# A change to a kernel

A Trainium2 kernel in Tile. Each change is traced through the code before it is run; then its result is given, and at the end why.

## The inputs

From the reference program:

~~~python
kernel_name = 'mk_conv_seq_d4_conv_nchw512_2cd87b'
~~~

The reference program's inputs, by name, type and shape:

~~~text
x: float32 [4, 512, 32, 32]
L0_conv_Wp: float32 [1536, 512]
L0_conv_bp: float32 [1536]
L0_conv_Wo: float32 [512, 512]
L0_conv_bo: float32 [512]
L1_conv_wq: float32 [64, 512]
L1_conv_bq: float32 [64]
L1_conv_wk: float32 [64, 512]
L1_conv_bk: float32 [64]
L1_conv_wv: float32 [512, 512]
L1_conv_bv: float32 [512]
L1_conv_gamma: float32 [1]
L2_conv_norm_w: float32 [512]
L2_conv_w_qkv: float32 [1536, 512]
L2_conv_b_qkv: float32 [1536]
L2_conv_w_proj: float32 [512, 512]
L2_conv_b_proj: float32 [512]
L3_conv_norm_w: float32 [512]
L3_conv_norm_b: float32 [512]
L3_conv_qkv_w: float32 [1536, 512]
L3_conv_qkv_b: float32 [1536]
L3_conv_proj_w: float32 [512, 512]
L3_conv_proj_b: float32 [512]
~~~

## The kernel

This version passes the check below. Parts that the changes do not touch are left out, as marked.

~~~python
import itertools
from contextlib import ExitStack
import numpy as np
import concourse.bacc as bacc
import concourse.bass as bass
import concourse.tile as tile
from concourse import mybir
from concourse._compat import with_exitstack
from concourse.bass_utils import run_bass_kernel_spmd
from concourse.masks import make_identity
F32 = mybir.dt.float32
AF = mybir.ActivationFunctionType
ALU = mybir.AluOpType
AX = mybir.AxisListType
P = 128
B = 4
C = 512
S = 1024
NC = C // P
NT = S // P
TB = 512
NTB = S // TB
QT = TB // P
M = 64
# ... lines 25 to 37 left out
COL = {}
for _name, _n in COLS:
    COL[_name] = sum(n for _, n in COLS[: len(COL)])
NCOLS = sum(n for _, n in COLS)
@with_exitstack
def general_path(ctx: ExitStack, tc: tile.TileContext, d: dict, out: bass.AP):
    nc = tc.nc
    const = ctx.enter_context(tc.tile_pool(name="const", bufs=1))
    xpool = ctx.enter_context(tc.tile_pool(name="xpool", bufs=1))
    wpool = ctx.enter_context(tc.tile_pool(name="wpool", bufs=1))
    work = ctx.enter_context(tc.tile_pool(name="work", bufs=1))
    small = ctx.enter_context(tc.tile_pool(name="small", bufs=4))
# ... lines 50 to 53 left out
    def acc_tile():
        return ps_acc.tile([P, TB], F32, tag="acc", name="acc")
    def load_wqkv(src, split=False):
        t = wpool.tile([P, NC, 3 * C], F32, tag="wqkv", name="wqkv")
# ... lines 58 to 63 left out
        t = wpool.tile([P, NC, C], F32, tag="wo", name="wo")
        nc.sync.dma_start(t, src.rearrange("(c p) o -> p c o", p=P))
        return t
    xs = [xpool.tile([P, NC, S], F32, tag=f"x{b}", name=f"x{b}") for b in range(B)]
    xin = d["x"].rearrange("b (c p) s -> b p c s", p=P)
    xout = out.rearrange("b (c p) s -> b p c s", p=P)
    cols = const.tile([P, NCOLS], F32, name="cols")
    nc.sync.dma_start(cols, d["cols"])
    wqkv, wview = load_wqkv(d["wqkv0"], split=True)
# ... lines 73 to 75 left out
    wo = load_wo(d["wo0"])
    for b in range(1, B):
        nc.sync.dma_start(xs[b], xin[b])
    wqk1 = work.tile([P, NC, 2 * M], F32, tag="xn", bufs=2, name="wqk1")
    nc.sync.dma_start(wqk1, d["wqk1"].rearrange("(c p) o -> p c o", p=P))
    wv1 = work.tile([P, NC, C], F32, tag="xn", bufs=2, name="wv1")
# ... lines 82 to 104 left out
    def col(name, c, p0=0, p1=P):
        return cols[p0:p1, COL[name] + c : COL[name] + c + 1]
    def project_qkv(wqkv, bias, scale, src):
        q = work.tile([P, NC, S], F32, tag="q", name="q")
        k = work.tile([P, NC, S], F32, tag="k", name="k")
        v = work.tile([P, NT, C], F32, tag="v", name="v")
        for tb in range(NTB):
            xb = src(tb)
            for o in range(2 * NC):
                ps = acc_tile()
                for c in range(NC):
                    nc.tensor.matmul(
                        ps, lhsT=wqkv[:, c, bass.ts(o, P)], rhs=xb[:, c, :],
                        start=(c == 0), stop=(c == NC - 1),
                    )
                if o < NC:
                    nc.vector.tensor_scalar(
                        q[:, o, bass.ts(tb, TB)], ps, col(bias, o), scale, ALU.add, ALU.mult
                    )
                else:
                    nc.scalar.activation(
                        k[:, o - NC, bass.ts(tb, TB)], ps, AF.Identity, bias=col(bias, o)
                    )
            for t in range(QT):
                ps = acc_tile()
                for c in range(NC):
                    nc.tensor.matmul(
                        ps, lhsT=xb[:, c, bass.ts(t, P)], rhs=wqkv[:, c, 2 * C : 3 * C],
                        start=(c == 0), stop=(c == NC - 1),
                    )
                if t % 2:
                    nc.scalar.copy(v[:, tb * QT + t, :], ps)
                else:
                    nc.vector.tensor_copy(v[:, tb * QT + t, :], ps)
        return q, k, v
    def attention(b, q, k, v, heads, bias, wo, bo, hooks, last):
        hd = C // heads
# ... lines 142 to 150 left out
        def scores(i):
            qb, h, t = items[i]
            chunks, p0, p1 = head_rows(h)
# ... lines 154 to 171 left out
        def transposes(i):
            qb, h, t = items[i]
            if t == 0:
                pts[qb, h] = [
                    work.tile([P, NT // 2, TB], F32, tag="pt", bufs=3, name="pt") for _ in range(2)
                ]
            pr = probs.pop(i)
            for half in range(2):
# ... lines 180 to 182 left out
                dst = pts[qb, h][half][:, :, bass.ts(t, P)]
# ... lines 184 to 187 left out
        def values(qb, h):
            pt = pts.pop((qb, h))
            if h == 0:
                ots[qb] = work.tile([P, NC, TB], F32, tag="ot", name="ot")
            chunks, p0, p1 = head_rows(h)
            for c in chunks:
# ... lines 194 to 201 left out
                nc.scalar.activation(
                    ots[qb][p0:p1, c, :], ps[p0:p1, :], AF.Identity,
                    bias=col(bias, 2 * NC + c, p0, p1),
                )
        def project_out(qb):
            ot = ots.pop(qb)
            for o in range(NC):
# ... lines 209 to 214 left out
                xv = x[:, o, bass.ts(qb, TB)]
# ... lines 216 to 235 left out
    def attention_layer(wqkv, wo, bias, bo, heads, norm=None, after_qkv=None, last=False):
        scale = float(C // heads) ** -0.5
        steps = NTB * heads * QT
        ready = {}
        def normed(b, tb):
            ready[b, tb] = norm(b, tb)
# ... lines 242 to 244 left out
        for b in range(B):
            if norm is None:
                src = lambda tb: xs[b][:, :, bass.ts(tb, TB)]
            else:
                src = lambda tb: ready.pop((b, tb))
            q, k, v = project_qkv(wqkv, bias, scale, src)
            hooks = {}
# ... lines 252 to 258 left out
    wqkv = load_wqkv(d["wqkv2"])
    wo = load_wo(d["wo2"])
    bv1 = work.tile([P, C], F32, tag="pr", bufs=2, name="bv1")
    nc.sync.dma_start(bv1, d["bv1"].partition_broadcast(P))
    def softplus(z, e, u, l):
        nc.vector.scalar_tensor_tensor(e, z, -1.0, z, ALU.mult, ALU.min)
        nc.scalar.activation(e, e, AF.Exp)
        nc.vector.tensor_scalar(u, e, 1.0, None, ALU.add)
        nc.scalar.activation(l, u, AF.Ln)
        nc.vector.scalar_tensor_tensor(u, u, 1.0, e, ALU.subtract, ALU.subtract)
        nc.vector.tensor_tensor(l, l, u, ALU.subtract)
        nc.vector.scalar_tensor_tensor(z, z, 0.0, l, ALU.max, ALU.add)
    def linear_attention(b):
# ... lines 272 to 274 left out
        for tb in range(NTB):
# ... lines 276 to 285 left out
        ps = acc_tile()
# ... lines 287 to 310 left out
        kv = work.tile([M, C], F32, tag="pt", bufs=3, name="kv")
        ps = acc_tile()
# ... lines 313 to 318 left out
        ps = acc_tile()
# ... lines 320 to 324 left out
        for tb in range(NTB):
# ... lines 326 to 328 left out
            rd = work.tile([M, TB], F32, tag="pt", bufs=3, name="rd")
            nc.vector.reciprocal(rd, ps[:M, :])
            nc.vector.tensor_tensor(qv, qv, rd, ALU.mult)
            for o in range(NC):
                ps = acc_tile()
                nc.tensor.matmul(ps, lhsT=kv[:, bass.ts(o, P)], rhs=qv, start=True, stop=True)
                xv = x[:, o, bass.ts(tb, TB)]
# ... lines 336 to 340 left out
    def layer_norm(b, tb):
        x = xs[b][:, :, bass.ts(tb, TB)]
        xn = work.tile([P, NC, TB], F32, tag="xn", bufs=2, name="ln")
# ... lines 344 to 356 left out
        nc.scalar.activation(rstd, var, AF.Sqrt, bias=eps, scale=1.0 / C)
# ... lines 358 to 363 left out
    wqkv3 = []
# ... lines 365 to 369 left out
    def group_norm(b, tb):
        x = xs[b]
        if tb == 0:
# ... lines 373 to 396 left out
            nc.vector.tensor_tensor(a, a, cols[:, COL["nw3"] : COL["nw3"] + NC], ALU.mult)
            nc.vector.tensor_tensor(sh, gm, a, ALU.mult)
            nc.vector.tensor_tensor(sh, cols[:, COL["nb3"] : COL["nb3"] + NC], sh, ALU.subtract)
            affine[b] = a, sh
        a, sh = affine[b]
        xn = work.tile([P, NC, TB], F32, tag="xn", bufs=2, name="gn")
        for c in range(NC):
            nc.vector.tensor_scalar(
                xn[:, c, :], x[:, c, bass.ts(tb, TB)], a[:, c : c + 1], sh[:, c : c + 1],
                ALU.mult, ALU.add,
            )
        return xn
    wo = load_wo(d["wo3"])
    attention_layer(wqkv3[0], wo, "bqkv3", "bo3", heads=4, norm=group_norm, last=True)
@with_exitstack
def plain_path(ctx: ExitStack, tc: tile.TileContext, d: dict, out: bass.AP, count):
    nc = tc.nc
    const = ctx.enter_context(tc.tile_pool(name="const", bufs=1))
    xpool = ctx.enter_context(tc.tile_pool(name="xpool", bufs=1))
    wpool = ctx.enter_context(tc.tile_pool(name="wpool", bufs=1))
    work = ctx.enter_context(tc.tile_pool(name="work", bufs=1))
    small = ctx.enter_context(tc.tile_pool(name="small", bufs=2))
# ... lines 419 to 421 left out
    def acc_tile():
        return ps_acc.tile([P, TB], F32, tag="acc", name="acc")
    def two_tile(name):
        return ps_sc.tile([P, 2, TB], F32, tag="sc", name=name)
    def row_tile(name):
        return work.tile([P, TB], F32, tag="row", bufs=3, name=name)
    def pt_tile(name):
# ... lines 429 to 434 stand in the diff
        t = wpool.tile([P, NC, 3 * C], F32, tag="wqkv", name="wqkv")
        nc.sync.dma_start(t, src.rearrange("(c p) o -> p c o", p=P))
        return t
    def load_wo(src):
# ... lines 439 to 448 stand in the diff
    wqkv0 = wpool.tile([P, NC, 3 * C], F32, tag="wqkv", name="wqkv")
    wview = d["wqkv0"].rearrange("(c p) o -> p c o", p=P)
    for c in range(NC):
        nc.sync.dma_start(xs[0][:, c, :TB], xin[0, :, c, :TB])
# ... lines 453 to 462 stand in the diff
    wv1 = chunks_tile("xn", "wv1", 2)
    nc.sync.dma_start(wv1, d["wv1"].rearrange("(c p) o -> p c o", p=P))
    block1 = chunks_tile("xn", "block1", 2)
    wqk1 = block1[:, 0, :].rearrange("p (c o) -> p c o", c=NC)
    nc.sync.dma_start(wqk1, d["wqk1"].rearrange("(c p) o -> p c o", p=P))
    feat = block1[:, 1:3, :].rearrange("p a s -> p (a s)")
    kv = block1[:, 3, :]
    bv1 = const.tile([P, C], F32, name="bv1")
    nc.sync.dma_start(bv1, d["bv1"].partition_broadcast(P))
# ... lines 472 to 474 left out
    nc.sync.dma_start(gamma, d["gamma"].partition_broadcast(P))
# ... lines 476 to 481 left out
    UNITS = B * NTB * (NC + 1 + NC)
# ... lines 483 to 494 left out
    def col(name, c, p0=0, p1=P):
        return cols[p0:p1, COL[name] + c : COL[name] + c + 1]
    def product(ps, lhs, rhs):
        for c in range(NC):
            nc.tensor.matmul(ps, lhsT=lhs(c), rhs=rhs(c), start=(c == 0), stop=(c == NC - 1))
    later, pieces = [], []
    def tick():
        for item in later:
            item[0] -= 1
        while later and later[0][0] <= 0:
            later.pop(0)[1]()
    def slot():
        tick()
        if pieces:
            pieces.pop(0)()
    def flush():
        while later:
# ... lines 512 to 584 stand in the diff
            ]
            for i, (f, o) in enumerate(order):
# ... lines 587 to 637 stand in the diff
        pair = hd < P
        x = xs[b]
        groups = NC // nk
        nsteps = NT if pair else NT // 2
        steps = [
            (qb, g, i) for qb in range(NTB) for g in range(groups) for i in range(nsteps)
        ]
        pts, accs, rds, outs, ots = {}, {}, {}, {}, {}
        half = lambda i: slice(i * P // 2, (i + 1) * P // 2)
        def scores(n):
            qb, g, i = steps[n]
            ps = two_tile("sc")
            if pair:
                for h, s in itertools.product(range(2), range(2)):
                    nc.tensor.matmul(
                        ps[half(h), s, :], lhsT=key(g, i)[half(s), half(h)],
                        rhs=q[half(s), g, bass.ts(qb, TB)], start=True, stop=True,
# ... lines 655 to 663 left out
            pt = pt_tile("pt")
            nc.scalar.activation(pt, ps, AF.Exp, scale=scale)
            pts[n] = pt
            if i == 1:
                accs[qb, g] = acc = sum_tile("sum")
                nc.vector.tensor_tensor(acc, pts[n - 1], pt, ALU.add)
            elif i > 1:
                acc = accs[qb, g]
                nc.vector.tensor_tensor(acc, acc, pt, ALU.add)
            if i == nsteps - 1 and not pair:
                nc.vector.tensor_tensor(acc[:, 0, :], acc[:, 0, :], acc[:, 1, :], ALU.add)
        def values(n):
            qb, g, i = steps[n]
            pt = pts.pop(n)
            if i == 0:
                outs[qb, g] = [acc_tile() for _ in range(2 if pair else nk)]
            if pair:
# ... lines 681 to 687 stand in the diff
                    if g == 0:
                        ots[qb] = chunks_tile("ot", "ot")
                    lower, upper = outs.pop((qb, g))
                    o = ots[qb][:, g, :]
                    nc.scalar.copy(o, lower)
                    nc.vector.tensor_tensor(o, o, upper, ALU.add)
                return
            for s in range(2):
                j = 2 * i + s
# ... lines 697 to 703 stand in the diff
            acc = accs.pop((qb, g))
            ps = acc_tile() if groups > 1 else two_tile("rowsum")[:, 0, :]
            if pair:
                upper = acc_tile()
                for s, r in itertools.product(range(2), range(2)):
                    nc.tensor.matmul(
                        (ps, upper)[r][half(s), :], lhsT=ones[half(r), :hd],
                        rhs=acc[half(r), s, :], start=True, stop=True,
                    )
                lower, ps = ps, row_tile("rs")
                nc.scalar.copy(ps, lower)
# ... lines 715 to 717 left out
            rd = rds[qb, g] = row_tile("rd")
            nc.vector.reciprocal(rd, ps)
            n = next(unit)
            nc.vector.tensor_reduce(tops[:, 0, n : n + 1], ps, AX.X, ALU.max)
            nc.vector.tensor_reduce(tops[:, 1, n : n + 1], rd, AX.X, ALU.max)
        def normalise(qb, g):
            rd = rds.pop((qb, g))
            if wo is None:
                for m, o in enumerate(outs.pop((qb, g))):
                    t = row_tile("t")
                    nc.vector.tensor_tensor(t, o, rd, ALU.mult)
                    xv = x[:, m, bass.ts(qb, TB)]
                    nc.vector.scalar_tensor_tensor(
                        xv, t, bo[:, m : m + 1], xv, ALU.add, ALU.add
                    )
            else:
                if g == 0 and not pair:
                    ots[qb] = chunks_tile("ot", "ot")
                for m, o in enumerate([ots[qb][:, g, :]] if pair else outs.pop((qb, g))):
# ... lines 737 to 743 stand in the diff
            ot = ots.pop(qb)
            for o in range(NC):
                ps = acc_tile()
                product(ps, lambda c: wo[:, c, bass.ts(o, P)], lambda c: ot[:, c, :])
                finish(qb, o, ps)
        def end_program(qb):
            ot = ots.pop(qb)
            two = [two_tile("out") for _ in range(NC // 2)]
            for o in range(NC):
                for c in range(NC - 1):
                    nc.tensor.matmul(
                        two[o // 2][:, o % 2, :], lhsT=wo[:, c, bass.ts(o, P)], rhs=ot[:, c, :],
# ... lines 756 to 758 left out
            for o in sorted(range(NC), key=lambda o: o % 2):
                ps = two[o // 2][:, o % 2, :]
                nc.tensor.matmul(
                    ps, lhsT=wo[:, NC - 1, bass.ts(o, P)], rhs=ot[:, NC - 1, :],
# ... lines 763 to 767 left out
        for m in range(0, len(steps) + 2, per):
# ... lines 769 to 771 left out
            for n in range(m, m + per):
                if n >= 2:
# ... lines 774 to 778 left out
                    tick()
                    if final and pair:
                        later.append([1, lambda qb=qb, g=g: (sum_rows(qb, g), normalise(qb, g))])
                    elif final:
                        normalise(qb, g)
                    if n - 2 == len(steps) - 1 and end is not None:
                        flush()
                        end_program(qb)
                    elif final and g == groups - 1 and wo is not None:
                        later.append([2 * per + 1, lambda qb=qb: project_out(qb)])
                if parts:
                    parts.pop(0)()
                if n in hooks:
                    parts.extend(hooks[n]())
        while parts:
            parts.pop(0)()
    def softplus(z, e, u, l):
        nc.vector.scalar_tensor_tensor(e, z, -1.0, z, ALU.mult, ALU.min)
        nc.scalar.activation(e, e, AF.Exp)
        nc.vector.tensor_scalar(u, e, 1.0, None, ALU.add)
        nc.scalar.activation(l, u, AF.Ln)
# ... lines 800 to 806 stand in the diff
        def features(tb):
            if tb == 0:
                t["ps"] = two_tile("feat")
            product(
                t["ps"][:, tb, :], lambda c: wqk1[:, c, :], lambda c: x[:, c, bass.ts(tb, TB)]
# ... lines 812 to 824 stand in the diff
        def transpose_x(i):
            ps = two_tile("xt")
            for s in range(2):
                for c in range(NC):
# ... lines 829 to 835 stand in the diff
                nc.scalar.copy(t["xt", i], ps)
        def transpose_keys():
            ps = two_tile("keys")[:, 0, :]
            for j in range(NT):
                nc.tensor.transpose(ps[:, bass.ts(j, M)], feat[M:, bass.ts(j, P)], ident[M:, M:])
            kf = row_tile("kf")
            nc.scalar.copy(kf, ps)
            t["kf"] = kf.rearrange("p (t m) -> p t m", m=M)
            part = t["part"] = small.tile([P, 2, M], F32, tag="kpart", bufs=1, name="kpart")
            nc.vector.tensor_reduce(
                part[:, 0, :], kf.rearrange("p (t m) -> p m t", m=M), AX.X, ALU.add
            )
            nc.vector.tensor_copy(part[:, 1, :], part[:, 0, :])
        def keys_times_x(i):
            if i == 0:
                t["kx"] = acc_tile()
            xt = t.pop(("xt", i))
            for s in range(2):
                nc.tensor.matmul(
                    t["kx"][s * M : (s + 1) * M, :], lhsT=t["kf"][:, 2 * i + s, :],
                    rhs=xt[:, s, :], start=(i == 0), stop=(i == NT // 2 - 1),
                )
            if i == NT // 2 - 1:
                kx = row_tile("kx")
                nc.scalar.copy(kx, t["kx"])
                t["kx"] = kx
        def sum_keys():
            ps = two_tile("ksum")[:, 0, :M]
            nc.tensor.matmul(
                ps, lhsT=t["part"].rearrange("p a m -> p (a m)"), rhs=ones[:, :M],
# ... lines 866 to 884 left out
        def transpose_kx():
            ps = two_tile("kxt")[:, 0, :]
            for c in range(NC):
                nc.tensor.transpose(ps[:, bass.ts(c, P)], t["kx"][:, bass.ts(c, P)], ident)
            halves = row_tile("kxh")
            nc.scalar.copy(halves, ps)
            h = halves.rearrange("p (c a m) -> p c a m", c=NC, m=M)
            kxt = t["kxt"] = row_tile("kxt").rearrange("p (c a m) -> p c a m", c=NC, m=M)
# ... lines 893 to 896 left out
        def keys_times_values():
            ps = two_tile("kv")[:, 0, :]
            product(
                ps, lambda c: t["kxt"][:, c].rearrange("p a m -> p (a m)"), lambda c: wv1[:, c, :]
            )
            nc.vector.scalar_tensor_tensor(kv, bv1, t["kcol"], ps, ALU.mult, ALU.add)
        def update(tb):
            ps = [two_tile("upd") for _ in range(NC // 2)]
            for o in range(NC):
                h = slice(o % 2 * M, (o % 2 + 1) * M)
                nc.tensor.matmul(
                    ps[o // 2][:, o % 2, :], lhsT=kv[h, bass.ts(o, P)],
                    rhs=feat[h, bass.ts(tb, TB)], start=True, stop=True,
                )
            for o in range(NC):
                xv = x[:, o, bass.ts(tb, TB)]
                nc.vector.scalar_tensor_tensor(
                    xv, ps[o // 2][:, o % 2, :], t["gate"][:, o : o + 1], xv, ALU.mult, ALU.add
                )
# ... lines 916 to 934 stand in the diff
        x = xs[b][:, :, bass.ts(tb, TB)]
        t = {}
        def add():
            s = t["s"] = row_tile("s")
            nc.vector.tensor_tensor(s, x[:, 0, :], x[:, 1, :], ALU.add)
            for c in range(2, NC):
                nc.vector.tensor_tensor(s, s, x[:, c, :], ALU.add)
        def center():
            xn = tiles[tb]
            t["ps"] = two_tile("lnsums")
            mean = t["ps"][:, 0, :]
            nc.tensor.matmul(mean, lhsT=ones, rhs=t["s"], start=True, stop=True)
            for c in range(NC):
                nc.vector.scalar_tensor_tensor(
                    xn[:, c, :], mean, -1.0 / C, x[:, c, :], ALU.mult, ALU.add
                )
            for c in range(NC):
                sq = row_tile("sq")
                nc.scalar.activation(sq, xn[:, c, :], AF.Square)
# ... lines 954 to 957 left out
        def scale():
            xn = tiles[tb]
            var = t["ps"][:, 1, :]
            nc.tensor.matmul(var, lhsT=ones, rhs=t["sq"], start=True, stop=True)
            rstd = row_tile("rstd")
            nc.scalar.activation(rstd, var, AF.Sqrt, bias=eps, scale=1.0 / C)
# ... lines 964 to 970 left out
    def group_norm(b, tb, xn):
# ... lines 972 to 981 left out
        def means():
            ps = two_tile("gmean")[:, 0, : 2 * NC]
# ... lines 984 to 986 left out
            gs = t["gs"] = small.tile([P, NC, 2], F32, tag="gs", bufs=1, name="gs")
            nc.vector.tensor_copy(gs.rearrange("p c s -> p (c s)"), ps)
            dm = t["dm"] = small.tile([P, NC], F32, tag="dm", bufs=1, name="dm")
            nc.vector.tensor_tensor(dm, mv[:, :, 0], gs[:, :, 0], ALU.subtract)
            nc.vector.tensor_tensor(dm, dm, dm, ALU.mult)
        def variances():
            gm, gv = t["gs"][:, :, 0], t["gs"][:, :, 1]
            ps = two_tile("gvar")[:, 0, :NC]
            nc.tensor.matmul(ps, lhsT=g, rhs=t["dm"], start=True, stop=True)
            a = small.tile([P, NC], F32, tag="ga", name="ga")
            sh = small.tile([P, NC], F32, tag="gb", name="gb")
            nc.vector.tensor_tensor(a, ps, gv, ALU.add)
            nc.scalar.activation(a, a, AF.Sqrt, bias=eps)
            nc.vector.reciprocal(a, a)
            nc.vector.tensor_tensor(a, a, cols[:, COL["nw3"] : COL["nw3"] + NC], ALU.mult)
            nc.vector.tensor_tensor(sh, gm, a, ALU.mult)
            nc.vector.tensor_tensor(sh, cols[:, COL["nb3"] : COL["nb3"] + NC], sh, ALU.subtract)
            affine[b] = a, sh
        def scale():
            a, sh = affine[b]
            for c in range(NC):
                nc.vector.tensor_scalar(
# ... lines 1009 to 1015 stand in the diff
        nc.vector.tensor_scalar(ok, tops.rearrange("p a n -> p (a n)"), LIMIT, None, ALU.is_le)
        row = const.tile([P, 1], F32, name="row")
        nc.vector.tensor_reduce(row, ok, AX.X, ALU.min)
        ps = acc_tile()
# ... lines 1020 to 1038 stand in the diff
                return [t[:, tb, :, :] for tb in range(NTB)]
            return [chunks_tile("xn", "ln", 2) for _ in range(NTB)]
        def fold(ps, left, right, o):
            product(ps, lambda c: w2[:, left + c, bass.ts(o, P)], lambda c: right[:, c, :])
        wk = w2[:, NC : 2 * NC, :]
        two = two_tile("g")
        gps = {o: two[:, o, :] for o in range(2)}
        for o in gps:
            fold(gps[o], 0, wk, o)
        xn = normed_tiles(0)
        norms = [layer_norm(0, tb, xn) for tb in range(NTB)]
        norms[0][0]()
        tick()
        norms[0][1]()
        rows = sum_tile("rows")[:1]
        def bias_row(i, part, w):
            ps = acc_tile()[:1, :]
            product(ps, lambda c: col("bqkv2", part + c), lambda c: w[:, c, :])
            nc.scalar.copy(rows[:, i, :], ps)
# ... lines 1058 to 1066 stand in the diff
            if ps is None:
                ps = acc_tile()
                fold(ps, 0, wk, o)
            nc.scalar.copy(gq[:, o, :], ps)
            if o not in gps:
                slot()
        hv = w2[:, :NC, :]
        for o in range(NC):
            ps = acc_tile()
            fold(ps, 2 * NC, wo2, o)
            nc.scalar.copy(hv[:, o, :], ps)
            slot()
            if o == 1:
                bias_row(1, 2 * NC, wo2)
        ps = acc_tile()
# ... lines 1082 to 1084 left out
                    ps[:, s * NC + o : s * NC + o + 1], lhsT=rows[:, s, bass.ts(o, P)],
                    rhs=ones[:1, :1], start=True, stop=True,
                )
        uq = const.tile([P, NC], F32, name="uq")
        nc.vector.tensor_copy(uq, ps[:, :NC])
        bo2 = const.tile([P, NC], F32, name="bo2")
        nc.vector.tensor_tensor(
# ... lines 1092 to 1104 stand in the diff
                lambda i, j, o: gq[:, 2 * j : 2 * j + 2, bass.ts(i * half + o, P)],
                normed(xn),
                lambda i, o: uq[:, i * half + o : i * half + o + 1],
                lambda i, tb, o: q[:, i * half + o, bass.ts(tb, TB)],
# ... lines 1109 to 1136 stand in the diff
                xn = after
        def group_normed(b, tb, ready):
            ready[tb] = chunks_tile("xn", "gn", 2)
            return group_norm(b, tb, ready[tb])
        ready = {0: first}
# ... lines 1142 to 1150 stand in the diff
                ready = {}
                for tb in range(NTB):
                    hooks[NT + tb * NT] = (
# ... lines 1154 to 1160 stand in the diff
def conv_seq(ctx: ExitStack, tc: tile.TileContext, d: dict, out: bass.AP):
    nc = tc.nc
    flag = ctx.enter_context(tc.tile_pool(name="flag", bufs=1))
    count = flag.tile([1, 1], mybir.dt.int32, name="count")
    plain_path(tc, d, out, count)
    good = nc.values_load(count, min_val=0, max_val=P)
    with tc.If(good < P):
        general_path(tc, d, out)
def kernel(**inputs):
    f = {n: np.asarray(a) for n, a in inputs.items()}
    t = lambda a: np.ascontiguousarray(a.T)
# ... lines 1172 to 1183 left out
    arrays = {
        "x": np.ascontiguousarray(f["x"].reshape(B, C, S)),
        "cols": t(np.concatenate(vectors).reshape(NCOLS, P)),
        "wqkv0": t(by_part(f["L0_conv_Wp"])),
        "wo0": t(f["L0_conv_Wo"]),
        "wqk1": t(np.concatenate([f["L1_conv_wq"], f["L1_conv_wk"]])),
        "wv1": t(f["L1_conv_wv"]),
        "bq1": np.ascontiguousarray(f["L1_conv_bq"].reshape(M, 1)),
        "bk1": np.ascontiguousarray(f["L1_conv_bk"]),
        "bv1": np.ascontiguousarray(f["L1_conv_bv"]),
        "gamma": np.ascontiguousarray(f["L1_conv_gamma"]),
        "wqkv2": t(f["L2_conv_w_qkv"]),
        "wo2": t(f["L2_conv_w_proj"]),
        "wqkv3": t(f["L3_conv_qkv_w"]),
        "wo3": t(f["L3_conv_proj_w"]),
        "bqk1": np.ascontiguousarray(
            np.concatenate([f["L1_conv_bq"], f["L1_conv_bk"]]).reshape(2 * M, 1)
# ... lines 1201 to 1206 stand in the diff
    d = {
        n: nc.dram_tensor(f"in_{n}", a.shape, mybir.dt.from_np(a.dtype), kind="ExternalInput").ap()
        for n, a in arrays.items()
    }
    out = nc.dram_tensor("out_0", (B, C, S), F32, kind="ExternalOutput").ap()
    with tile.TileContext(nc) as tc:
        conv_seq(tc, d, out)
    r = run_bass_kernel_spmd(nc, [{f"in_{n}": a for n, a in arrays.items()}], core_ids=[0])
    return np.asarray(r.results[0]["out_0"]).reshape(B, C, 32, 32)
~~~

## The check

Each version is built for the chip and then run in the instruction-level simulator with its race detector on. The run must end, and the outputs must be finite and agree with the reference within bounds. A version can fail by a data race, a semaphore race, a deadlock, NaN or inf, wrong values, a read of memory that it has not written, or a refusal by the build. The simulator fills memory that was never written with NaN and refuses most reads of bytes that still belong to an earlier tile. Tile gives a tile its slot at its first write; tiles of one tag take their slots in the order in which the code first writes them, while other ready work may be reordered; a deadlock over slots is found when the kernel is built. The race detector takes semaphore waits and drains, with what follows from them, as order. Queue order serves between TensorE's matmuls and transposes, except in the row-tile case below; on another engine it does not order a compute instruction's write after an earlier compute instruction's read, whatever the distance. It also counts as data races, when nothing orders them, two engines on one PSUM bank and 32-partition quadrant, reads included; two matmuls from different row tiles of one tiling mode into one bank and quadrant; and two Pool instructions in which different Q7 cores both read or both write the same 16 partitions, the cores being counted from each operand's start partition. A wait on an engine's compute instruction covers its earlier compute instructions. Most reads of SBUF or PSUM bytes last written under another tensor's name are refused, padding included.

## Change 1, to the kernel above

~~~diff
--- before.py
+++ after.py
@@ -429,6 +429,8 @@
         return work.tile([P, 2, TB], F32, tag="pt", bufs=4, name=name)
     def sum_tile(name):
         return work.tile([P, 2, TB], F32, tag="sum", bufs=2, name=name)
+    def v_tiles():
+        return [work.tile([P, 2, C], F32, tag=f"v{i}", name=f"v{i}") for i in range(NT // 2)]
     def chunks_tile(tag, name, bufs=1):
         return work.tile([P, NC, TB], F32, tag=tag, bufs=bufs, name=name)
     def load_wqkv(src):
@@ -439,10 +441,22 @@
         t = wpool.tile([P, NC, C], F32, tag="wo", name="wo")
         nc.sync.dma_start(t, src.rearrange("(c p) o -> p c o", p=P))
         return t
-    def load_bv(src):
-        t = wpool.tile([P, C], F32, tag="bv", name="bv")
-        nc.sync.dma_start(t, src.partition_broadcast(P))
-        return t
+    def load_bias(bv, wo, tiles):
+        w = wo.rearrange("(c p) i -> p c i", p=P)
+        row = row_tile("bv")
+        nc.sync.dma_start(row, bv.partition_broadcast(P))
+        for i, t in enumerate(tiles):
+            nc.sync.dma_start(t, w[:, 2 * i : 2 * i + 2, :])
+        return row, tiles
+    def values_bias(name, loaded):
+        row, tiles = loaded
+        bo = small.tile([P, NC], F32, tag=name, bufs=1, name=name)
+        for i, t in enumerate(tiles):
+            for s in range(2):
+                nc.gpsimd.tensor_tensor(t[:, s, :], t[:, s, :], row, ALU.mult)
+            nc.vector.tensor_reduce(bo[:, 2 * i : 2 * i + 2], t, AX.X, ALU.add)
+        nc.vector.tensor_tensor(bo, bo, cols[:, COL[name] : COL[name] + NC], ALU.add)
+        return bo
     xs = [xpool.tile([P, NC, S], F32, tag=f"x{b}", name=f"x{b}") for b in range(B)]
     xin = d["x"].rearrange("b (c p) s -> b p c s", p=P)
     xout = out.rearrange("b (c p) s -> b p c s", p=P)
@@ -453,10 +467,10 @@
         nc.sync.dma_start(wqkv0[:, c, :C], wview[:, c, :C])
     cols = const.tile([P, NCOLS], F32, name="cols")
     nc.sync.dma_start(cols, d["cols"])
-    for part in range(1, 3):
-        nc.sync.dma_start(wqkv0[:, :, bass.ts(part, C)], wview[:, :, bass.ts(part, C)])
-    bv0 = load_bv(d["bv0"])
+    nc.sync.dma_start(wqkv0[:, :, C : 2 * C], wview[:, :, C : 2 * C])
     nc.sync.dma_start(xs[0][:, :, TB:], xin[0, :, :, TB:])
+    nc.sync.dma_start(wqkv0[:, :, 2 * C :], wview[:, :, 2 * C :])
+    loaded0 = load_bias(d["bv0"], d["wo0n"], v_tiles()[:2])
     wo0 = load_wo(d["wo0"])
     for b in range(1, B):
         nc.sync.dma_start(xs[b], xin[b])
@@ -512,73 +526,99 @@
             later.pop(0)[1]()
         while pieces:
             pieces.pop(0)()
-    def sum_inputs(spare, inputs):
-        t = [spare[:, 2 * i : 2 * i + 2, :] for i in range(4)]
+    def sum_inputs(tiles, inputs):
+        t = tiles
         nc.vector.tensor_tensor(t[0], inputs(0, 1), inputs(0, 0), ALU.subtract)
         nc.vector.tensor_tensor(t[1], inputs(1, 1), t[0], ALU.subtract)
         nc.vector.tensor_tensor(t[2], inputs(1, 1), inputs(0, 1), ALU.subtract)
         nc.vector.tensor_tensor(t[3], inputs(1, 0), t[1], ALU.subtract)
         return t
-    def seven_products(n, weights, inputs, bias, dst, sums, held=False):
-        add, sub = ALU.add, ALU.subtract
-        def sum_weights(o):
-            w = lambda i, j: weights(i, j, o)
-            s = sum_tile("ws").rearrange("p a (c m) -> p (a c) m", m=P)
-            s1, s2, s3, s4 = (s[:, 2 * i : 2 * i + 2, :] for i in range(4))
-            nc.gpsimd.tensor_tensor(s1, w(1, 0), w(1, 1), add)
-            nc.gpsimd.tensor_tensor(s2, s1, w(0, 0), sub)
-            nc.gpsimd.tensor_tensor(s3, w(0, 0), w(1, 0), sub)
-            nc.gpsimd.tensor_tensor(s4, w(0, 1), s2, sub)
-            return s1, s2, s3, s4
-        def mult(ps, lhs, rhs, start=True, stop=True):
-            for m in range(2):
-                nc.tensor.matmul(
-                    ps, lhsT=lhs[:, m, :], rhs=rhs[:, m, :], start=(start and m == 0),
-                    stop=(stop and m == 1), skip_group_check=True,
-                )
+    def sum_weights(s, w):
+        nc.gpsimd.tensor_tensor(s[0], w(1, 0), w(1, 1), ALU.add)
+        nc.gpsimd.tensor_tensor(s[1], s[0], w(0, 0), ALU.subtract)
+        nc.gpsimd.tensor_tensor(s[2], w(0, 0), w(1, 0), ALU.subtract)
+        nc.gpsimd.tensor_tensor(s[3], w(0, 1), s[1], ALU.subtract)
+        return s
+    def block_sums(w):
+        s = sum_tile("ws").rearrange("p a (c m) -> p (a c) m", m=P)
+        return sum_weights([s[:, 2 * i : 2 * i + 2, :] for i in range(4)], w)
+    def tokens_moving(ps, w, x, m, o, start, stop):
+        nc.tensor.matmul(
+            ps, lhsT=w[:, m, :], rhs=x[:, m, :], start=start, stop=stop, skip_group_check=True
+        )
+    def seven_products(
+        n, weights, inputs, bias, dst, sums, ws=None, matmul=tokens_moving, view=lambda ps: ps,
+        slots=0, held=False, first=False,
+    ):
         stt = nc.vector.scalar_tensor_tensor
-        one, five, seven, ws = {}, {}, {}, {}
-        def p1(o):
-            one[o] = two_tile("first")[:, 0, :] if held and o < 2 else acc_tile()
-            mult(one[o], weights(0, 0, o), inputs(0, 0), stop=False)
-            nc.scalar.copy(dst(0, 1, o), one[o])
-        def p2(o):
-            mult(one[o], weights(0, 1, o), inputs(1, 0), start=False)
-            nc.scalar.activation(dst(0, 0, o), one.pop(o), AF.Identity, bias=bias(0, o))
+        one, five, seven, made = {}, {}, {}, {}
+        inner = lambda o: block_sums(lambda i, j: weights(i, j, o))
+        def mult(o, ps, w, x, start=True, stop=True, ms=(0, 1)):
+            for m in ms:
+                matmul(ps, w, x, m, o, start and m == 0, stop and m == 1)
+        def join(out, ps, i, o, other):
+            if bias is None:
+                nc.vector.tensor_tensor(out, view(ps), other, ALU.add)
+            else:
+                stt(out, view(ps), bias(i, o), other, ALU.add, ALU.add)
+        def p1(o, ms=(0, 1)):
+            if 0 in ms:
+                one[o] = two_tile("first")[:, 0, :] if held and o < 2 else acc_tile()
+            mult(o, one[o], weights(0, 0, o), inputs(0, 0), stop=False, ms=ms)
+            if 1 in ms:
+                nc.scalar.copy(dst(0, 1, o), view(one[o]))
+        def p2(o, ms=(0, 1)):
+            mult(o, one[o], weights(0, 1, o), inputs(1, 0), start=False, ms=ms)
+            if 1 in ms and bias is None:
+                nc.scalar.copy(dst(0, 0, o), view(one.pop(o)))
+            elif 1 in ms:
+                nc.scalar.activation(dst(0, 0, o), one.pop(o), AF.Identity, bias=bias(0, o))
         def p3(o):
-            mult(five[o], ws[o][3], inputs(1, 1), start=False)
-            stt(dst(0, 1, o), five.pop(o), bias(0, o), dst(0, 1, o), add, add)
+            mult(o, five[o], made[o][3], inputs(1, 1), start=False)
+            join(dst(0, 1, o), five.pop(o), 0, o, dst(0, 1, o))
         def p4(o):
-            mult(seven[o], weights(1, 1, o), t4, start=False)
-            stt(dst(1, 0, o), seven.pop(o), bias(1, o), dst(0, 1, o), add, add)
+            mult(o, seven[o], weights(1, 1, o), t[3], start=False)
+            join(dst(1, 0, o), seven.pop(o), 1, o, dst(0, 1, o))
         def p5(o):
             five[o] = acc_tile()
-            mult(five[o], ws[o][0], t1, stop=False)
-            stt(dst(1, 1, o), five[o], bias(1, o), dst(1, 1, o), add, add)
+            mult(o, five[o], made[o][0], t[0], stop=False)
+            join(dst(1, 1, o), five[o], 1, o, dst(1, 1, o))
         def p6(o):
             ps = acc_tile()
-            mult(ps, ws[o][1], t2)
-            nc.vector.tensor_tensor(dst(0, 1, o), dst(0, 1, o), ps, add)
+            mult(o, ps, made[o][1], t[1])
+            nc.vector.tensor_tensor(dst(0, 1, o), dst(0, 1, o), view(ps), ALU.add)
         def p7(o):
             seven[o] = acc_tile()
-            mult(seven[o], ws[o][2], t3, stop=False)
-            nc.vector.tensor_tensor(dst(1, 1, o), dst(0, 1, o), seven[o], add)
+            mult(o, seven[o], made[o][2], t[2], stop=False)
+            nc.vector.tensor_tensor(dst(1, 1, o), dst(0, 1, o), view(seven[o]), ALU.add)
+        if first:
+            for f in (p1, p2):
+                for m in range(2):
+                    for o in range(n):
+                        f(o, (m,))
+            for o in range(2):
+                made[o] = inner(o)
+            t = sums()
+        else:
+            calls = [(p1, 0), (p1, 1), (p2, 0), (p2, 1)]
+            if n > 2:
+                calls += [(p1, 2), (p1, 3), (p2, 2), (p2, 3)]
+            for i, (f, o) in enumerate(calls):
+                f(o)
+                if i < 2:
+                    made[o] = (ws or inner)(o)
+                if i == 1:
+                    tick()
+                if i == min(5, len(calls) - 1):
+                    t = sums()
+                    while later:
+                        later.pop(0)[1]()
+                if i % 2 and i // 2 >= len(calls) // 2 - slots:
+                    slot()
         for a in range(0, n, 2):
             for o in (a, a + 1):
-                p1(o)
-                if a == 0:
-                    ws[o] = sum_weights(o)
-            if a == 0:
-                tick()
-            for o in (a, a + 1):
-                p2(o)
-        t1, t2, t3, t4 = sums()
-        while later:
-            later.pop(0)[1]()
-        for a in range(0, n, 2):
-            for o in (a, a + 1):
-                if o not in ws:
-                    ws[o] = sum_weights(o)
+                if o not in made:
+                    made[o] = inner(o)
             order = [
                 (p6, a), (p7, a), (p6, a + 1), (p5, a), (p4, a), (p7, a + 1), (p3, a), (p5, a + 1),
                 (p4, a + 1), (p3, a + 1),
@@ -587,51 +627,64 @@
                 f(o)
                 if i % 2:
                     slot()
-    def project_qkv(wqkv, bv, bias, src, first=False, held=False):
-        q = work.tile([P, NC, S], F32, tag="q", name="q")
-        k = work.tile([P, NC, S], F32, tag="k", name="k")
-        v = work.tile([P, NT, C], F32, tag="v", name="v")
-        if first:
-            for tb in range(NTB):
-                xb = src(tb)
-                qps = {o: acc_tile() for o in range(NC)}
-                for c in range(NC):
-                    for o in range(NC):
-                        nc.tensor.matmul(
-                            qps[o], lhsT=wqkv[:, c, bass.ts(o, P)], rhs=xb[:, c, :],
-                            start=(c == 0), stop=(c == NC - 1),
-                        )
-                for o in range(2 * NC):
-                    if o < NC:
-                        nc.vector.tensor_scalar(
-                            q[:, o, bass.ts(tb, TB)], qps[o], col(bias, o), None, ALU.add
-                        )
-                    else:
-                        ps = acc_tile()
-                        product(ps, lambda c: wqkv[:, c, bass.ts(o, P)], lambda c: xb[:, c, :])
-                        nc.scalar.activation(
-                            k[:, o - NC, bass.ts(tb, TB)], ps, AF.Identity, bias=col(bias, o)
-                        )
-        else:
-            inputs = lambda j, tb: src(tb)[:, 2 * j : 2 * j + 2, :]
-            seven_products(
-                NC,
-                lambda i, j, o: wqkv[:, 2 * j : 2 * j + 2, i * C + o * P : i * C + (o + 1) * P],
-                inputs,
-                lambda i, o: col(bias, i * NC + o),
-                lambda i, tb, o: (q, k)[i][:, o, bass.ts(tb, TB)],
-                lambda: sum_inputs(v, inputs),
-                held,
-            )
+    def weights_moving(ps, w, x, m, o, start, stop):
+        for r in range(2):
+            nc.tensor.matmul(
+                ps[:, bass.ts(r, C // 2)], lhsT=x[:, m, bass.ts(2 * o + r, P)], rhs=w[:, m, :],
+                start=(start and r == 0), stop=stop, skip_group_check=True,
+            )
+    def project_v(vt, w, inputs, sums, room):
+        weights = lambda i, j: w[:, 2 * j : 2 * j + 2, i * C // 2 : (i + 1) * C // 2]
+        halves = room.rearrange("p c (a m) -> p c a m", a=2)
+        ws = sum_weights([halves[:, i] for i in range(NC)], weights)
+        seven_products(
+            2,
+            lambda i, j, o: weights(i, j),
+            inputs,
+            None,
+            lambda i, tb, o: vt[2 * tb + o][:, :, i * C // 2 : (i + 1) * C // 2],
+            lambda: sums,
+            lambda o: ws,
+            weights_moving,
+            lambda ps: ps.rearrange("p (r m) -> p r m", r=2),
+            slots=2,
+        )
+    def project_v_plain(vt, w, src):
         for t in range(NT):
             ps = acc_tile()
             xb = src(t // QT)
-            product(
-                ps, lambda c: xb[:, c, bass.ts(t % QT, P)], lambda c: wqkv[:, c, 2 * C : 3 * C]
-            )
-            nc.vector.tensor_tensor(v[:, t, :], ps, bv, ALU.add)
+            product(ps, lambda c: xb[:, c, bass.ts(t % QT, P)], lambda c: w[:, c, :])
+            if t % 2:
+                nc.scalar.copy(vt[t // 2][:, t % 2, :], ps)
+            else:
+                nc.vector.tensor_copy(vt[t // 2][:, t % 2, :], ps)
             slot()
-        return q, k, v
+    def project_qkv(wqkv, bias, src, vt, first=False, held=False):
+        q = work.tile([P, NC, S], F32, tag="q", name="q")
+        k = work.tile([P, NC, S], F32, tag="k", name="k")
+        inputs = lambda j, tb: src(tb)[:, 2 * j : 2 * j + 2, :]
+        made = []
+        def sums():
+            made.extend(sum_inputs([pt_tile("t") for _ in range(4)], inputs))
+            return made
+        seven_products(
+            NC,
+            lambda i, j, o: wqkv[:, 2 * j : 2 * j + 2, i * C + o * P : i * C + (o + 1) * P],
+            inputs,
+            lambda i, o: col(bias, i * NC + o),
+            lambda i, tb, o: (q, k)[i][:, o, bass.ts(tb, TB)],
+            sums,
+            slots=1,
+            held=held,
+            first=first,
+        )
+        assert len(pieces) <= 7
+        wv = wqkv[:, :, 2 * C :]
+        if held:
+            project_v_plain(vt, wv, src)
+        else:
+            project_v(vt, wv, inputs, made, chunks_tile("ot", "ws"))
+        return q, k
     def attention(b, q, key, v, heads, scale, wo, bo, hooks={}, last=False, end=None):
         hd = C // heads
         nk = max(1, hd // P)
@@ -681,7 +734,7 @@
                 for s, r in itertools.product(range(2), range(2)):
                     nc.tensor.matmul(
                         outs[qb, g][r][half(s), :],
-                        lhsT=v[half(r), i, g * P + s * hd : g * P + (s + 1) * hd],
+                        lhsT=v[i // 2][half(r), i % 2, g * P + s * hd : g * P + (s + 1) * hd],
                         rhs=pt[half(r), s, :], start=(i == 0), stop=(i == NT - 1),
                     )
                 if i == NT - 1:
@@ -697,7 +750,7 @@
                 for m, ps in enumerate(outs[qb, g]):
                     c0 = (g * nk + m) * P
                     nc.tensor.matmul(
-                        ps, lhsT=v[:, j, c0 : c0 + P], rhs=pt[:, s, :],
+                        ps, lhsT=v[j // 2][:, j % 2, c0 : c0 + P], rhs=pt[:, s, :],
                         start=(j == 0), stop=(j == NT - 1),
                     )
         def sum_rows(qb, g):
@@ -737,7 +790,7 @@
                     nc.vector.tensor_tensor(ots[qb][:, g * nk + m, :], o, rd, ALU.mult)
         def finish(qb, o, ps):
             xv = x[:, o, bass.ts(qb, TB)]
-            nc.vector.scalar_tensor_tensor(xv, ps, col(bo, o), xv, ALU.add, ALU.add)
+            nc.vector.scalar_tensor_tensor(xv, ps, bo[:, o : o + 1], xv, ALU.add, ALU.add)
             if wo is not None and last:
                 nc.sync.dma_start(xout[b, :, o, bass.ts(qb, TB)], xv)
         def project_out(qb):
@@ -800,7 +853,7 @@
         nc.vector.scalar_tensor_tensor(u, u, 1.0, e, ALU.subtract, ALU.subtract)
         nc.vector.tensor_tensor(l, l, u, ALU.subtract)
         nc.vector.scalar_tensor_tensor(z, z, 0.0, l, ALU.max, ALU.add)
-    def linear_attention(b):
+    def linear_attention(b, scratch):
         x = xs[b]
         t = {}
         flat = lambda tile: tile.rearrange("p a s -> p (a s)")
@@ -812,13 +865,13 @@
             )
             if tb == NTB - 1:
                 nc.scalar.activation(feat, flat(t.pop("ps")), AF.Identity, bias=bqk1)
-                softplus(feat, flat(pt_tile("e")), flat(pt_tile("u")), flat(pt_tile("l")))
+                softplus(feat, *(flat(scratch(i)) for i in range(3)))
         def gates():
             gate = t["gate"] = small.tile([P, NC], F32, tag="gate", name="gate")
             gsum = small.tile([P, NC], F32, tag="gsum", name="gsum")
             nc.vector.tensor_reduce(gate, x, AX.X, ALU.max)
             for c in range(NC):
-                copy = flat(pt_tile("copy"))
+                copy = flat(scratch(3))
                 nc.scalar.activation(copy, x[:, c, :], AF.Identity, accum_out=gsum[:, c : c + 1])
             nc.vector.scalar_tensor_tensor(gate, gsum, 1.0 / S, gate, ALU.mult, ALU.add)
             nc.vector.tensor_scalar(gate, gate, gamma, None, ALU.mult)
@@ -829,7 +882,7 @@
                     nc.tensor.transpose(
                         ps[:, s, bass.ts(c, P)], x[:, c, bass.ts(2 * i + s, P)], ident
                     )
-            t["xt", i] = pt_tile("xt")
+            t["xt", i] = scratch((i + 3) % 4)
             if i % 2:
                 nc.vector.tensor_copy(t["xt", i], ps)
             else:
@@ -916,19 +969,21 @@
         def both(*fs):
             return lambda: [f() for f in fs]
         return [
+            gates,
             lambda: features(0),
             lambda: features(1),
             lambda: transpose_x(0),
             lambda: transpose_x(1),
             lambda: transpose_x(2),
-            gates,
             transpose_keys,
             lambda: transpose_x(3),
             both(lambda: keys_times_x(0), lambda: keys_times_x(1)),
             both(lambda: keys_times_x(2), lambda: keys_times_x(3), sum_keys),
             divide_queries,
             transpose_kx,
+            lambda: None,
             keys_times_values,
+            lambda: None,
             *[lambda tb=tb: update(tb) for tb in range(NTB)],
         ]
     def layer_norm(b, tb, tiles):
@@ -1009,7 +1064,8 @@
                     xn[:, c, :], x[:, c, bass.ts(tb, TB)], a[:, c : c + 1], sh[:, c : c + 1],
                     ALU.mult, ALU.add,
                 )
-        return [means, variances, scale] if tb == 0 else [scale]
+        idle = lambda: None
+        return [means, idle, variances, idle, scale] if tb == 0 else [scale]
     def verdict():
         assert next(unit) == UNITS
         ok = const.tile([P, 2 * UNITS], F32, name="ok")
@@ -1020,19 +1076,19 @@
         nc.tensor.matmul(ps[:1, :1], lhsT=row, rhs=ones[:, :1], start=True, stop=True)
         nc.vector.tensor_copy(count, ps[:1, :1])
     with tc.manual_schedule(engines={mybir.EngineType.PE}):
+        bo0 = values_bias("bo0", loaded0)
         for b in range(B):
+            vt = v_tiles()
             if b > 0:
-                pieces.extend([lambda: None] + linear_attention(b - 1))
-            q, k, v = project_qkv(
-                wqkv0, bv0, "bqkv0", lambda tb: xs[b][:, :, bass.ts(tb, TB)], first=(b == 0)
+                pieces.extend(linear_attention(b - 1, lambda i: vt[i]))
+            q, k = project_qkv(
+                wqkv0, "bqkv0", lambda tb: xs[b][:, :, bass.ts(tb, TB)], vt, first=(b == 0)
             )
             flush()
             if b == B - 1:
                 w2 = wpool.tile([P, 3 * NC, C], F32, tag="wqkv", name="w2")
                 nc.sync.dma_start(w2, d["w2"].rearrange("(c p) o -> p c o", p=P))
-            attention(
-                b, q, lambda c, j: k[:, c, bass.ts(j, P)], v, 8, 64.0**-0.5, wo0, "bo0"
-            )
+            attention(b, q, lambda c, j: k[:, c, bass.ts(j, P)], vt, 8, 64.0**-0.5, wo0, bo0)
         def normed_tiles(b):
             if b % 2 == 0:
                 t = work.tile([P, NTB, NC, TB], F32, tag="k", name="ln")
@@ -1058,9 +1114,9 @@
         bias_row(0, 0, wk)
         flush()
         wo2 = load_wo(d["wo2"])
-        lin = linear_attention(B - 1)
+        lin = linear_attention(B - 1, lambda i: pt_tile("l1"))
         norms[1][0]()
-        pieces.extend([norms[0][2], norms[1][1], lin[0], lin[1], norms[1][2], *lin[2:]])
+        pieces.extend([norms[0][2], norms[1][1], *lin[:2], norms[1][2], *lin[2:]])
         gq = chunks_tile("ot", "gq")
         for o in range(NC):
             ps = gps.get(o)
@@ -1092,13 +1148,17 @@
             bo2, ps[:, NC : 2 * NC], cols[:, COL["bo2"] : COL["bo2"] + NC], ALU.add
         )
         wo3 = load_wo(d["wo3"])
-        bv3 = load_bv(d["bv3"])
-        spare = w2[:, NC:, :]
+        spare = [w2[:, NC + 2 * i : NC + 2 * i + 2, :] for i in range(4)]
         normed = lambda xn: lambda j, tb: xn[tb][:, 2 * j : 2 * j + 2, :]
-        sums = lambda: sum_inputs(spare, normed(xn))
+        made = []
         for b in range(B):
             q = work.tile([P, NC, S], F32, tag="q", name="q")
-            v = work.tile([P, NT, C], F32, tag="v", name="v")
+            vt = v_tiles()
+            after = normed_tiles(b + 1)
+            def sums():
+                if b == 0:
+                    made.extend(sum_inputs(spare, normed(xn)))
+                return made
             half = NC // 2
             seven_products(
                 half,
@@ -1109,28 +1169,23 @@
                 sums,
                 held=(b > 0),
             )
-            for t in range(NT):
-                ps = acc_tile()
-                product(
-                    ps, lambda c: xn[t // QT][:, c, bass.ts(t % QT, P)], lambda c: hv[:, c, :]
-                )
-                nc.vector.tensor_copy(v[:, t, :], ps)
-                slot()
+            project_v(vt, hv, normed(xn), made, after[0])
             flush()
             hooks = {}
             if b + 1 < B:
-                after = normed_tiles(b + 1)
                 for tb in range(NTB):
                     hooks[3 * tb] = lambda tb=tb: layer_norm(b + 1, tb, after)
-                made = []
-                hooks[6] = lambda: [lambda: made.extend(sum_inputs(spare, normed(after)))]
-                sums = lambda made=made: made
+                hooks[6] = lambda: [lambda: sum_inputs(spare, normed(after))]
             else:
                 wqkv3 = load_wqkv(d["wqkv3"])
                 first = chunks_tile("ot", "gn")
                 hooks[1] = lambda: group_norm(0, 0, first)
+                loaded3 = load_bias(
+                    d["bv3"], d["wo3n"], [after[1][:, 2 * i : 2 * i + 2, :] for i in range(2)]
+                )
+                bo3 = values_bias("bo3", loaded3)
             attention(
-                b, q, lambda c, j: xn[j // QT][:, c, bass.ts(j % QT, P)], v, 1, float(C) ** -0.5,
+                b, q, lambda c, j: xn[j // QT][:, c, bass.ts(j % QT, P)], vt, 1, float(C) ** -0.5,
                 None, bo2, hooks,
             )
             if b + 1 < B:
@@ -1142,9 +1197,8 @@
         for part in group_normed(0, 1, ready):
             part()
         for b in range(B):
-            q, k, v = project_qkv(
-                wqkv3, bv3, "bqkv3", lambda tb: ready[tb], held=(b == 0)
-            )
+            vt = v_tiles()
+            q, k = project_qkv(wqkv3, "bqkv3", lambda tb: ready[tb], vt, held=(b == 0))
             flush()
             hooks = {}
             if b + 1 < B:
@@ -1154,7 +1208,7 @@
                         lambda tb=tb, ready=ready: group_normed(b + 1, tb, ready)
                     )
             attention(
-                b, q, lambda c, j: k[:, c, bass.ts(j, P)], v, 4, 128.0**-0.5, wo3, "bo3", hooks,
+                b, q, lambda c, j: k[:, c, bass.ts(j, P)], vt, 4, 128.0**-0.5, wo3, bo3, hooks,
                 True, verdict if b == B - 1 else None,
             )
 @with_exitstack
@@ -1201,6 +1255,8 @@
         ),
         "bv0": np.ascontiguousarray(by_part(f["L0_conv_bp"]).ravel()[2 * C :]),
         "w2": np.ascontiguousarray(f["L2_conv_w_qkv"]),
+        "wo0n": np.ascontiguousarray(f["L0_conv_Wo"]),
+        "wo3n": np.ascontiguousarray(f["L3_conv_proj_w"]),
         "bv3": np.ascontiguousarray(f["L3_conv_qkv_b"][2 * C :]),
     }
     nc = bacc.Bacc("TRN2", target_bir_lowering=False, num_devices=1)
~~~

### Trace

1. Hunks in order.
- Helpers: `v_tiles` makes four tiles, tags v0..v3, each [P,2,C]. `load_bias`/`values_bias` replace the broadcast `bv` tile with a row tile and two weight tiles (tag "row", bufs 3).
- Loads: the `wqkv0` parts are reordered and `load_bias` writes v0 and v1.
- `seven_products`: gains `ws`, `matmul`, `view`, `slots`, `first`. `sum_inputs` takes a list.
- `project_v`: a seven-product form whose weight sums go to `room`. `project_v_plain` is the old form.
- `project_qkv`: sums in four "pt" tiles (bufs 4), `room` from tag "ot" (bufs 1).
- Attention: reads `v[j // 2][:, j % 2, ...]`. `finish` reads `bo[:, o:o+1]`.
- `linear_attention`: takes `scratch`, `gates` goes first, and two idle pieces are added.
- Group norm: two idle pieces.
- Layer 2: `after = normed_tiles(b + 1)` moves ahead of the projections, and `project_v(..., after[0])` uses it as `room`. `load_bias` for layer 3 writes `after[1]`.
- Host: adds `wo0n` and `wo3n`.

2. Bias folding. Attention rows sum to one after the division, so Wo·bv + bo is the constant that leaves the output unchanged. `w = wo.rearrange("(c p) i -> p c i")` gives output row c*128+p. Tile i holds c = 2i and 2i+1; it is multiplied by the row and reduced over X into `bo[:, 2i:2i+2]`. All operands are SBUF, so Pool is legal. The arithmetic is right.

3. Do `loaded0` and batch 0's values collide in tags v0 and v1? `values_bias("bo0", loaded0)` comes before `vt = v_tiles()` in code. Its readers are Pool and VectorE, none waiting on a later matmul, so the slots come free.

4. Layer 0, b > 0: scratch in `vt` against the values. The piece list is gates, f0, f1, x0, x1, x2, keys, x3, k01, k23, div, kxt, idle, kv, idle, u0, u1, which is 17. Slots in `seven_products(NC)`: 8 calls with `slots=1` give one at i=7, and two loops of 10 give 5 each, 11 in all. Pieces 1 to 11 run, so k23, the last reader of any xt tile, precedes `project_v`. Six are left, within `assert len(pieces) <= 7`.

5. Scratch reuse inside those pieces: `copy` uses vt[3], softplus uses vt[0..2], and xt0..xt3 use vt[3], [0], [1], [2]. Each is written after the previous use has ended in code order, on tracked tiles. Nothing is overwritten while still needed.

6. Is the input of `linear_attention(b-1)` complete by its first piece? The pending `project_out` is in `later`. The loop at i=5 drains `later`, and the first slot is at i=7. That closes it. It also ends the use of "ot" before `chunks_tile("ot", "ws")` is written.

7. Shapes in `project_v`: `halves[:, i]` is [P,2,256], as is `weights(i, j)`. `weights_moving` writes `ps[:, 0:256]` and `ps[:, 256:512]` for token blocks 2o and 2o+1. `start` is true only at r=0, m=0. That clears the whole bank's bits, so the r=1 columns overwrite first and accumulate afterwards. `vt[2*tb+o]` is token pair 4tb+2o, which is correct. The signs of the seven products are those of the earlier form.

8. Layer 2, b=0: which slot does `after[0]` get? `normed_tiles(1)` returns `[chunks_tile("xn", "ln", 2) for _ in range(NTB)]`, tag "xn", two slots. The earlier tiles of that tag are `wv1` and `block1`. `block1` holds `wqk1`, `feat` and `kv`. Their last readers are in `linear_attention(B - 1)`: `keys_times_values` reads `wv1`, and `update(1)` reads `kv` and `feat`. `xn` for b=0 is in tag "k", so it takes no "xn" slot.

9. Have those pieces run by then? After `flush()`, `pieces` receives norms[0][2], norms[1][1], lin[0], lin[1], norms[1][2] and lin[2:], which is 3 + 17 = 20. Slots before `project_v`:
- gq loop: `if o not in gps`, so only o=2 and 3: 2.
- hv loop: 4.
- `seven_products(half, ...)` with n=2 and `slots=0`: the call loop needs i//2 >= 2, which never holds, so 0. The order loop gives 5.
That totals 11, and no printed `flush()` stands between. The three lines left out there fall just inside a small matmul loop; nothing printed suggests that they drain `pieces`.

10. The 11 pieces run are norms[0][2], norms[1][1], gates, f0, norms[1][2], f1, x0, x1, x2, keys, x3. Left are k01, k23, div, kxt, idle, kv, idle, u0, u1. So `wv1` and `block1` both still have readers to come.

11. `project_v(vt, hv, normed(xn), made, after[0])` first does `sum_weights` into `room`, the first write of `after[0]`. It needs an "xn" slot and neither is free. TensorE goes on: p1(0), p1(1), slot (k01), p2(0), p2(1), slot (k23). The next call is p6(0), whose matmul reads `made[0][1]`, which is in `room`. The kv piece is four slots further on (div, kxt, idle, kv), each behind matmuls such as p6 and p7.

12. Could TensorE pass those matmuls? The block stands under `tc.manual_schedule(engines={mybir.EngineType.PE})`, so TensorE keeps the code's order. p6 waits for `ws`, `ws` waits for an "xn" slot, the slot waits for the kv matmul on `wv1`, and that stands behind p6. The cycle is closed. Other engines' reordering cannot help, because the release needs a TensorE instruction.

13. Did the earlier code avoid this? There, `after` was first written from attention hooks, and `flush()` came after the value projection, so all pieces had been issued. The move takes away exactly that protection.

14. Remaining places. For b=1 and b=3, `after[0]` lies in tag "k", whose former `xn` ended with the previous attention. For b=2, the "xn" tiles of b=1 are done. At b=3, `after[1]` is loaded after `flush()` and read by `values_bias`, with no TensorE dependence. The held projection of layer 3 takes no "ot" room, so `first` is safe.

15. Weighing: layouts, biases and scratch hold. The slot cycle of steps 8 to 12 is certain on every schedule and is met when slots are assigned at build. The forecast is a deadlock over tag "xn" in layer 2, batch 0.

Verdict before the run: it deadlocks (chance of passing: 6 in 100).

### Result

The version deadlocked.

~~~text
DeadlockException: Deadlock detected!
Tile wqkv_6985 (needed by I-6986, InstDMACopy from kernel.py::438) is waiting for a slot of tag 'wqkv' (without tag= or offset=, a tile's tag is its name) of pool 'wpool' (bufs=1); all of that tag's slots are held by w2_4328.
Tile ln_5467 (needed by I-5593, InstTensorTensor from kernel.py::539) is waiting for a slot of tag 'xn' of pool 'work' (bufs=2); all of that tag's slots are held by block1_113, wv1_111.
Tile ln_6009 (needed by I-6072, InstTensorTensor from kernel.py::539) is waiting for a slot of tag 'k' of pool 'work' (bufs=1); all of that tag's slots are held by ln_5263.
If the tiles on a line above must be live at the same time, raise bufs= for their tag or give some of them another tag.
  line 1268, in kernel: with tile.TileContext(nc) as tc:
~~~

## Trying a fix

Steps 8 to 12 found this fault: `ln_5467` is `after[0]`, held out of tag 'xn' by `block1_113` and `wv1_111`, whose last readers stand behind p6 on TensorE. The 'k' and 'wqkv' lines belong to later users. A repair must issue the remaining pieces before `project_v`.

~~~diff
--- before.py
+++ after.py
@@ -1170,6 +1170,6 @@
                 held=(b > 0),
             )
+            flush()
             project_v(vt, hv, normed(xn), made, after[0])
-            flush()
             hooks = {}
             if b + 1 < B:
~~~

Nine pieces remain at batch 0. The moved `flush()` issues them all, including `keys_times_values` and both updates, before the first write of `after[0]`, so both 'xn' slots come free without p6. Nothing is appended to `later` or `pieces` by `project_v`, so no second flush is needed. The q products have given up their PSUM tiles by then. The remaining risk is a fault in batches 1 to 3 or layer 3 that the deadlock hid. Chance of passing: 84 in 100.

The patched version passed the check.

The pass confirms that issuing the nine pieces before `project_v` removes the slot cycle, and that no later fault lay behind it for the check; the patched version was not run on a chip. The patch cures the fault and keeps the whole change. It gives up interleaving those pieces with batch 0's value products. A third slot for tag `xn` would be another place to mend, if space allowed, so the sentence before the patch that a repair "must issue the remaining pieces before `project_v`" is too strict. Issuing the pieces only as far as `keys_times_values` would already free the slot of `wv1_111`, and `after[0]` needs one slot.

## Why change 1 failed

The deciding rule is Tile's: a tile takes its slot at its first write and holds it until its last use. A wait for a slot is therefore a deadlock when TensorE is kept in program order and the release needs a TensorE instruction that stands behind one needing the new tile. Before the change, `after` was written only from attention hooks, behind `flush()`, so every deferred reader had been issued.

On a chip. The build stops while the instructions are being ordered, so no program exists and nothing reaches a chip.

The trace in hindsight. The forecast was right, and by the real cause. Steps 8 to 12 decided it; step 11 named the write, and steps 8 and 10 both holders, that the message later printed. Step 9 leaned on three left-out lines, and step 12 took the meaning of `manual_schedule` from its name; the message fits both readings. Step 13 rightly names what protected the earlier kernel. The trace did not foresee the further waits on tags `wqkv` and `k`; both were gone once the pieces were issued earlier. The patched version keeps `project_v` for all four batches, and its pass agrees with step 14 on the later ones.

To carry over. When a change moves the first write of a pooled tile ahead of a flush of deferred work, count the pieces issued by then and check whether those left still use the tiles holding that tag's slots, and whether an engine kept in program order must use the new tile before issuing them.
